# A change to a kernel

A Trainium2 kernel in Tile for eight cores. Each change is traced through the code before it is run; then its result is given, and at the end why.

## The inputs

From the reference program:

~~~python
kernel_name = 'mk_adaln_d1_jaxref_r4_e93ad5'
~~~

The reference program's inputs, by name, type and shape, before any split over the cores:

~~~text
L0_attn_x: bfloat16 [4, 1024, 256]
L0_attn_W_q: bfloat16 [256, 256]
L0_attn_b_q: bfloat16 [256]
L0_attn_W_k: bfloat16 [256, 256]
L0_attn_b_k: bfloat16 [256]
L0_attn_W_v: bfloat16 [256, 256]
L0_attn_b_v: bfloat16 [256]
L0_attn_W_o: bfloat16 [256, 256]
L0_attn_b_o: bfloat16 [256]
L0_ffn_in_proj_w: bfloat16 [768, 256]
L0_ffn_in_proj_b: bfloat16 [768]
L0_ffn_out_proj_w: bfloat16 [256, 256]
L0_ffn_out_proj_b: bfloat16 [256]
L0_ffn_ln1_g: bfloat16 [256]
L0_ffn_ln1_b: bfloat16 [256]
L0_ffn_ln2_g: bfloat16 [256]
L0_ffn_ln2_b: bfloat16 [256]
L0_ffn_wg: bfloat16 [256, 8]
L0_ffn_w1: bfloat16 [8, 256, 1024]
L0_ffn_b1: bfloat16 [8, 1024]
L0_ffn_w2: bfloat16 [8, 1024, 256]
L0_ffn_b2: bfloat16 [8, 256]
L0_c: bfloat16 [4, 256]
L0_wmod: bfloat16 [256, 1536]
~~~

## The kernel

This version passes the check below. Parts that the changes do not touch are left out, as marked.

~~~python
import numpy as np
from concourse import mybir
import concourse.bass as bass
F16 = mybir.dt.float16
BF = mybir.dt.bfloat16
F32 = mybir.dt.float32
ALU = mybir.AluOpType
ACTF = mybir.ActivationFunctionType
AX = mybir.AxisListType
LN2 = float(np.log(2.0))
def input_shard_spec():
    ab = ("core_a", "core_b")
    e8 = ("core_a", "core_b", "hbm")
    return {
        "L0_attn_x": (ab, None, None),
        "L0_attn_W_q": ("hbm", None),
        "L0_attn_W_k": ("hbm", None),
        "L0_attn_W_v": ("hbm", None),
        "L0_attn_b_q": ("hbm",),
        "L0_attn_b_v": ("hbm",),
        "L0_attn_W_o": (None, "hbm"),
        "L0_ffn_out_proj_w": (e8, None),
# ... lines 23 to 29 left out
def _tables():
    r = np.arange(128)
    i = r % 16
    th = 1.0 / 10000.0 ** ((i % 8) / 8.0)
# ... lines 34 to 36 left out
    rope = np.stack([cos, sin], 1).astype(np.float16)
    import ml_dtypes
    bf = ml_dtypes.bfloat16
    I = np.eye(128, dtype=np.float32)
    PA = np.zeros((128, 128), np.float32)
    PB = np.zeros((128, 128), np.float32)
# ... lines 43 to 77 left out
    rev = np.tile((8 - np.arange(8))[None, :], (128, 1)).astype(np.float32)
# ... lines 79 to 91 left out
def kernel(tc, ins, outs):
    nc = tc.nc
    out = outs[0]
    A = lambda n: ins["L0_attn_" + n]
    F = lambda n: ins["L0_ffn_" + n]
# ... lines 97 to 100 left out
    with es:
# ... lines 102 to 105 left out
        T = lambda shape, dt, name, tag=None: sb.tile(shape, dt, name=name, tag=tag or name)
        cnt = [0]
        BUFS = {"s": 2, "o": 1, "b0": 1, "b1": 1, "b2": 1}
        def PS(shape, dt=F32, tag="x"):
            cnt[0] += 1
            return ps.tile(shape, dt, name="ps%d" % cnt[0], tag=tag, bufs=BUFS[tag])
        LAT = 0.2
        te = {"PE": 0.0, "ACT": 0.0, "DVE": 0.0, "PL": 0.0}
        class Thread:
            def __init__(self, t=0.0, e=None):
                self.t, self.e = t, e
        th = [Thread()]
        def op(e, cost):
            x = th[0]
            s0 = max(te[e], x.t + (LAT if x.e != e else 0.0))
            te[e] = x.t = s0 + cost
            x.e = e
        def size(ap):
            n = 1
            for d in ap.shape[1:]:
                n *= d
            return n
        class Eng:
            def __init__(self, real, e):
                self.real, self.e = real, e
# ... lines 131 to 147 left out
        V, S, PL = Eng(nc.vector, "DVE"), Eng(nc.scalar, "ACT"), Eng(nc.gpsimd, "PL")
        memset_v, memset_p = nc.vector.memset, nc.gpsimd.memset
        area = [0.0]
        def mm(out, lhsT, rhs, **kw):
            n = size(rhs)
            tp = kw.get("tile_position")
            if tp is not None:
                n /= 2 if lhsT.shape[0] < 128 or lhsT.shape[1] == 64 else 4
            op("PE", max(n, 40) / 2300.0)
            area[0] += size(rhs) * lhsT.shape[0] * lhsT.shape[1] / 16384.0
            return nc.tensor.matmul(out, lhsT=lhsT, rhs=rhs, **kw)
        def tr(out, in_, ident):
            op("PE", 128 / 2300.0)
            area[0] += 128
            return nc.tensor.transpose(out, in_, ident)
        free = {"b0": 0.0, "b1": 0.0, "b2": 0.0}
        used = {}
        def bank(shape, dt=F32, hold=False):
            tag = min(free, key=lambda k: free[k])
            th[0].t = max(th[0].t, free.pop(tag))
            t = PS(shape, dt, tag)
            used[tag] = hold
            t_of[id(t)] = tag
            keepalive.append(t)
            return t
        t_of, keepalive = {}, []
        def release(t):
            tag = t_of[id(t)]
            used.pop(tag)
            free[tag] = th[0].t + LAT
        def release_step():
            for tag in [k for k, h in used.items() if not h]:
                used.pop(tag)
                free[tag] = th[0].t + LAT
        DBG = False
        warm = T([128, 512], BF, "warm")
        memset_v(warm[:], 0.0)
        S.preload_act_table_set("natural_log_exp_and_others")
        xt = T([128, 8, 256], BF, "xt")
        xv = A("x").rearrange("b (s p) d -> p (b s) d", p=128)
        dma = nc.sync.dma_start
        ccol = T([128, 2], BF, "ccol")
        bqk = T([128, 2], BF, "bqk")
        dma(out=ccol[:], in_=ins["L0_c"].rearrange("b (c p) -> p (b c)", p=128), allow_slow_non_contiguous=True)
        dma(out=xt[:, 0:2], in_=xv[:, 0:2])
        dma(out=xt[:, 2:4], in_=xv[:, 2:4])
        wmod = T([128, 2, 1536], BF, "wmod")
        wmv = ins["L0_wmod"].rearrange("(c p) o -> p c o", p=128)
        cbf = T([128, cbf_np.shape[1]], BF, "cbf")
        S.dma_start(out=cbf[:], in_=nc.inline_tensor(cbf_np, name="cbf_t")[:, :])
        S.dma_start(out=wmod[:, :, 0:512], in_=wmv[:, :, 0:512])
        wqkv = T([128, 3, 256], BF, "wqkv")
        for i, n in ((1, "W_k"), (0, "W_q"), (2, "W_v")):
            dma(out=wqkv[:, i], in_=A(n)[:, :])
        c16 = T([128, c16_np.shape[1]], F16, "c16")
        PL.dma_start(out=c16[:], in_=nc.inline_tensor(c16_np, name="c16_t")[:, :])
        PL.dma_start(out=bqk[:, 0:1], in_=A("b_q").rearrange("(c p) -> p c", p=128), allow_slow_non_contiguous=True)
        PL.dma_start(out=bqk[:, 1:2], in_=A("b_k").rearrange("(c p) -> p c", p=128), allow_slow_non_contiguous=True)
        c32 = T([128, 6], F32, "c32")
        PL.dma_start(out=c32[:], in_=nc.inline_tensor(c32_np, name="c32_t")[:, :])
        pid = PL.partition_id()
        rope = T([128, 2, 1024], F16, "rope")
        ropet = nc.inline_tensor(rope_np, name="rope_t")
        dma(out=rope[:, :, 0:512], in_=ropet[:, :, 0:512])
        dma(out=xt[:, 4:8], in_=xv[:, 4:8])
        dma(out=rope[:, :, 512:1024], in_=ropet[:, :, 512:1024])
        cbf2 = T([128, cbf2_np.shape[1]], BF, "cbf2")
        dma(out=cbf2[:], in_=nc.inline_tensor(cbf2_np, name="cbf2_t")[:, :])
        rowsB = T([32, 128], BF, "rowsB")
        rb = {}
        nrow = 0
        w1 = T([128, 2, 1024], BF, "w1")
        dma(out=w1[:], in_=F("w1").rearrange("e (c p) f -> p (e c) f", p=128))
        w2 = T([128, 8, 256], BF, "w2")
        dma(out=w2[:], in_=F("w2").rearrange("e (c p) d -> p (e c) d", p=128))
        for n, ap, k in (("eb1", F("b1"), 8), ("eb2", F("b2"), 2)):
            dma(out=rowsB[nrow:nrow + k], in_=ap.rearrange("o (c p) -> (o c) p", p=128))
            rb[n] = nrow
            nrow += k
        for n, ap, k in (("b_o", A("b_o"), 2), ("b_v", A("b_v"), 1), ("g1", F("ln1_g"), 2), ("b1n", F("ln1_b"), 2),
                         ("g2", F("ln2_g"), 2), ("b2n", F("ln2_b"), 2), ("opb", F("out_proj_b"), 2),
                         ("ipb", F("in_proj_b"), 6)):
            dma(out=rowsB[nrow:nrow + k], in_=ap.rearrange("(c p) -> c p", p=128))
            rb[n] = nrow
            nrow += k
        xsS = T([128, 8, 256], BF, "xsS")
        xsv = A("x")[0].rearrange("(g r q) d -> g q r d", g=4, r=8)
        for g in range(4):
            dma(out=xsS[32 * g:32 * g + 32], in_=xsv[g])
        dma(out=wmod[:, :, 512:1536], in_=wmv[:, :, 512:1536])
        wo = T([128, 2, 128], BF, "wo")
        dma(out=wo[:], in_=A("W_o").rearrange("(c p) d -> p c d", p=128))
        opl = T([32, 256], BF, "opl")
        dma(out=opl[:], in_=F("out_proj_w")[:, :])
        ipl = T([96, 256], BF, "ipl")
        PL.dma_start(out=ipl[0:64], in_=F("in_proj_w")[bass.ds(pid * 64, 64)])
        PL.dma_start(out=ipl[64:96], in_=F("in_proj_w")[bass.ds(pid * 32 + 512, 32)])
        isc = T([96, 1], F32, "isc")
        PL.dma_start(out=isc[:], in_=nc.inline_tensor(isc_np, name="isc_t")[bass.ds(pid, 1)].rearrange("o p -> p o"), allow_slow_non_contiguous=True)
        tabL = T([128, 2, 256], BF, "tabL")
        dma(out=tabL[:, 0], in_=F("ln1_g").rearrange("(a f) -> a f", a=1).to_broadcast([128, 256]))
        dma(out=tabL[:, 1], in_=F("ln1_b").rearrange("(a f) -> a f", a=1).to_broadcast([128, 256]))
        wg = T([128, 2, 8], BF, "wg")
        dma(out=wg[:], in_=F("wg").rearrange("(c p) e -> p c e", p=128))
        c16b = T([128, c16b_np.shape[1]], F16, "c16b")
# ... lines 253 to 255 left out
        PL.dma_start(out=ltm[:], in_=ltt[bass.ds(pid, 1)].rearrange("o p e -> p (o e)"))
        Ib = cbf[:, 0:128]
        PA, PB = cbf[:, 128:256], cbf[:, 256:384]
# ... lines 259 to 285 left out
        def wqkv_T(c):
            wp = PS([128, 5, 128], BF, "b%d" % c)
            for i, P_, k_ in ((1, PA, 2), (1, PB, 3), (0, PA, 0), (0, PB, 1), (2, Ib, 4)):
                tr(wp[:, k_], wqkv[:, i, c * 128:(c + 1) * 128], P_)
            S.copy(out=wT[:, c], in_=wp[:])
        def warmup(n):
            wps = PS([128, 512], tag="b2")
            for _ in range(n):
                mm(wps[:], lhsT=warm[:, 0:128], rhs=warm[:], start=True, stop=True)
        def rstd(mv, n, tag):
            r = wk.tile([128, n], F32, name="rstd_" + tag)
            S.activation(out=r[:], in_=mv[:, :, 1], func=ACTF.Ln, bias=epsb[:])
            S.activation(out=r[:], in_=r[:], func=ACTF.Exp, scale=-0.5)
            return r
        def neg_mr(mv, r, n, tag):
            nm = wk.tile([128, n], F32, name="nmr_" + tag)
            V.scalar_tensor_tensor(out=nm[:], in0=mv[:, :, 0], scalar=-1.0, in1=r[:], op0=ALU.mult, op1=ALU.mult)
            return nm
        QT = T([128, 1024], F16, "QT")
        KT = T([128, 1024], F16, "KT")
        KM = [T([128, 1024], F16, "KE"), T([128, 1024], F16, "KO")]
        QM = [T([128, 1024], F16, "QE"), T([128, 1024], F16, "QO")]
        hT = T([128, 2, 1024], F16, "hT")
        sqs = [T([128, 2, 512], BF, "sq0"), T([128, 2, 512], BF, "sq1")]
        abq = [[T([128, 2, 512], F16, "ab%d%d" % (c, k)) for k in range(2)] for c in range(2)]
# ... lines 311 to 313 left out
        def ln_stats(c):
            t0 = 4 * c
            st = wk.tile([128, 4, 6], F32, name="bst")
            mv = mvs[c]
            for i in range(4):
                V.bn_stats(out=st[:, i], in_=xt[:, t0 + i])
                if i:
                    V.bn_aggr(out=mv[:, i - 1], in_=st[:, i - 1])
            V.bn_aggr(out=mv[:, 3], in_=st[:, 3])
        def ln_apply(c, r, nm, eng):
            t0 = 4 * c
            for i in range(4):
                eng[i].tensor_scalar(out=xns[c][:, i], in0=xt[:, t0 + i], scalar1=r[:, i:i + 1], scalar2=nm[:, i:i + 1],
                                     op0=ALU.mult, op1=ALU.add)
        def h_trans(c, d, act, tag=None):
            tp = PS([128, 512], F16, tag) if tag else bank([128, 512], F16)
            for i in range(4):
                tr(tp[:, i * 128:(i + 1) * 128], xns[c][:, i, d * 128:(d + 1) * 128], I16)
            cs = slice(c * 512, (c + 1) * 512)
            if act:
                S.activation(out=hT[:, d, cs], in_=tp[:], func=ACTF.Identity, scale=ca1[:, d:d + 1], bias=modc[:, d:d + 1])
            else:
                V.tensor_scalar(out=hT[:, d, cs], in0=tp[:], scalar1=ca1[:, d:d + 1], scalar2=modc[:, d:d + 1], op0=ALU.mult, op1=ALU.add)
        def proj(c, qk, j, lo=0, hi=512, tag=None, act=False, sq=None, first=False):
            ab = abq[c][qk]
            cs = slice(c * 512 + lo, c * 512 + hi)
            pq = PS([128, 512], tag=tag) if tag else bank([128, 512])
            for d in range(2):
                mm(pq[:, lo:hi], lhsT=wT[:, d, 2 * qk + j], rhs=hT[:, d, cs], start=(d == 0), stop=(d == 1))
            bcol = bAB[:, 2 * qk + j:2 * qk + j + 1]
            if first:
                with Off("sqf"):
                    S.activation(out=sqs[c][:, qk, lo:hi], in_=pq[:, lo:hi], func=ACTF.Square, bias=bcol)
                sq = None
            if act:
                S.activation(out=ab[:, j, lo:hi], in_=pq[:, lo:hi], func=ACTF.Identity, bias=bcol)
            else:
                V.tensor_scalar(out=ab[:, j, lo:hi], in0=pq[:, lo:hi], scalar1=bcol, scalar2=None, op0=ALU.add)
            if sq == "act":
                S.activation(out=sqs[c][:, qk, lo:hi], in_=pq[:, lo:hi], func=ACTF.Square, bias=bcol)
            elif sq is not None:
                sq.tensor_tensor(out=sqs[c][:, qk, lo:hi], in0=ab[:, 0, lo:hi], in1=ab[:, 0, lo:hi], op=ALU.mult)
        def rot(c, qk, lo=0, hi=512):
            ab = abq[c][qk]
            cs = slice(c * 512 + lo, c * 512 + hi)
            V.tensor_tensor(out=ab[:, :, lo:hi], in0=ab[:, :, lo:hi], in1=rope[:, :, cs], op=ALU.mult)
            V.tensor_tensor(out=(KT if qk else QT)[:, cs], in0=ab[:, 0, lo:hi], in1=ab[:, 1, lo:hi], op=ALU.add)
        def knorms(c, tag=None):
            kp = PS([128, 512], tag=tag) if tag else bank([128, 512])
            mm(kp[:], lhsT=knorm, rhs=sqs[c][:, 1], start=True, stop=True)
            V.tensor_reduce(out=kmx[:, c:c + 1], in_=kp[:], axis=AX.X, op=ALU.max)
            V.tensor_scalar(out=kmc[c][:], in0=kmx[:, 0:1], scalar1=kmx[:, 1:2], scalar2=510.0, op0=ALU.max, op1=ALU.max)
        def kmask(c, e, act=False):
            cs = slice(c * 512, c * 512 + 512)
            if act:
                S.activation(out=KM[e][:, cs], in_=KT[:, cs], func=ACTF.Identity, scale=c32[:, e:e + 1], bias=c32[:, 2 + e:3 + e])
            else:
                V.tensor_scalar(out=KM[e][:, cs], in0=KT[:, cs], scalar1=c32[:, e:e + 1], scalar2=c32[:, 2 + e:3 + e],
                                op0=ALU.mult, op1=ALU.add)
        Us = [T([128, 512], F32, "U0"), T([128, 512], F32, "U1")]
        def qnorms(c, lo, hi=512, tag=None):
            qp_ = PS([128, 512], tag=tag) if tag else bank([128, 512])
            mm(qp_[:, lo:hi], lhsT=qnorm, rhs=sqs[c][:, 0, lo:hi], start=True, stop=True)
            U = Us[c]
            S.activation(out=U[:, lo:hi], in_=qp_[:, lo:hi], func=ACTF.Ln, bias=tiny[:], scale=kmc[c][:])
            S.activation(out=U[:, lo:hi], in_=U[:, lo:hi], func=ACTF.Exp, scale=0.5)
        def qshift(c, e, lo, hi=512):
            us = slice(c * 512 + lo, c * 512 + hi)
            V.scalar_tensor_tensor(out=QM[e][:, us], in0=Us[c][:, lo:hi], scalar=c32[:, 4 + e:5 + e], in1=QT[:, us],
                                   op0=ALU.mult, op1=ALU.add)
        def vproj(c, act, tag=None):
            t0 = 4 * c
            vp = PS([128, 4, 128], tag=tag) if tag else bank([128, 4, 128])
            for i in range(4):
                for d in range(2):
                    mm(vp[:, i], lhsT=hT[:, d, (t0 + i) * 128:(t0 + i + 1) * 128], rhs=wT[:, d, 4], start=(d == 0), stop=(d == 1))
            vv = vp[:].rearrange("p s (h i) -> p s h i", i=16)
            if act:
                S.copy(out=Vp[:, t0:t0 + 4, :, 0:16], in_=vv)
            else:
                V.tensor_copy(out=Vp[:, t0:t0 + 4, :, 0:16], in_=vv)
        def prep0():
# ... lines 396 to 409 left out
            for o in range(4):
                for c in range(2):
                    mm(mp[:, o:o + 1], lhsT=wmod[:, c, o * 128:(o + 1) * 128], rhs=silu[:, c:c + 1], start=(c == 0), stop=(c == 1))
            for i in range(2):
                for j, P_ in enumerate((PA, PB)):
# ... lines 415 to 421 left out
            h_trans(0, 1, True, "b1")
            ln_stats(1)
            proj(0, 1, 0, tag="b2", act=True, sq="act")
            r1n[0] = rstd(mvs[1], 4, "c")
            proj(0, 1, 1, tag="o")
            proj(0, 0, 0, 256, 512, tag="b0", act=True, sq="act")
            proj(0, 0, 1, 256, 512, tag="b1")
            nm1 = neg_mr(mvs[1], r1n[0], 4, "c")
            ln_apply(1, r1n[0], nm1, [PL, PL, PL, PL])
            rot(0, 1)
            knorms(0, tag="b2")
            kmask(0, 0, True)
            kmask(0, 1, False)
            qnorms(0, 256, tag="b0")
            rot(0, 0, 256, 512)
            qshift(0, 0, 256)
            qshift(0, 1, 256)
            vproj(0, True, tag="o")
            warmup(5)
        r1n = {}
        ev = {}
        class Off:
            def __init__(self, name):
                self.name = name
            def __enter__(self):
                self.old = th[0]
                th[0] = Thread(self.old.t, self.old.e)
            def __exit__(self, *a):
                ev[self.name] = th[0].t
                th[0] = self.old
        def dep(*names):
            th[0].t = max([th[0].t] + [ev[n] + LAT for n in names])
        def prep1():
            h_trans(1, 0, False)
            h_trans(1, 1, True)
            done.add("hT1")
            yield 1
            proj(1, 1, 0, sq="act", first=True)
            ev["sqk"] = th[0].t
            yield 1
            proj(1, 0, 0, 0, 256, sq="act", first=True)
            yield 1
            knorms(1)
            with Off("kmc"):
                pass
            yield 1
            proj(1, 0, 1, 0, 256)
            rot(1, 0, 0, 256)
            yield 1
            dep("kmc")
            qnorms(1, 0, 256)
            qshift(1, 0, 0, 256)
            qshift(1, 1, 0, 256)
            done.add("q1")
        def prep1q():
            proj(1, 0, 0, 256, 512, act=le(), sq="act")
            yield 1
            proj(1, 0, 1, 256, 512, act=le())
            rot(1, 0, 256, 512)
            yield 1
            qnorms(1, 256, 512)
            qshift(1, 0, 256)
            qshift(1, 1, 256)
            done.add("q2")
        def le():
            return te["ACT"] < te["DVE"]
        def prep1k():
            proj(1, 1, 1, act=le())
            yield 0
            rot(1, 1)
            kmask(1, 0, le())
            kmask(1, 1)
            yield 1
            vproj(1, le())
            done.add("k1")
        done = set()
        mpb = T([128, 8, 4], F32, "mpb")
        def exact_rows(tp):
            for ti in range(2):
                t = 2 * tp + ti
                md = mpad[:, ti].rearrange("p (j c) -> p j c", c=16)
                nb = (t + 2) // 2
                for j in range(4):
                    rs = slice(32 * j, 32 * j + 32)
                    for b in range(nb):
                        s0 = 256 * b
                        n = min(256, 128 * (t + 1) - s0)
                        sp = bank([128, 2, 256])
                        for k, e in enumerate((1, 0)):
                            mm(sp[:, k, 0:n], lhsT=QT[rs, t * 128:(t + 1) * 128], rhs=KM[e][rs, s0:s0 + n], start=(k == 0), stop=False,
                               tile_position=(32 * j, 0), skip_group_check=True)
                        if b == nb - 1:
                            mm(sp[:, :, n - 128:n], lhsT=Ib, rhs=m0m.unsqueeze(1).to_broadcast([128, 2, 128]), start=False, stop=True, skip_group_check=True)
                        dst = md[:, 2 * j:2 * j + 2, 0] if nb == 1 else mpb[:, 2 * j:2 * j + 2, b]
                        V.tensor_reduce(out=dst, in_=sp[:, :, 0:n], axis=AX.X, op=ALU.max, negate=True)
                        yield 1
                if nb > 1:
                    V.tensor_reduce(out=md[:, :, 0], in_=mpb[:, :, 0:nb], axis=AX.X, op=ALU.min)
            mt = bank([128, 2, 128], F16)
            for t in range(2):
                tr(mt[:, t], mpad[:, t], I16)
            us = slice(256 * tp, 256 * tp + 256)
            for e in range(2):
                V.scalar_tensor_tensor(out=QM[e][:, us], in0=mt[:].rearrange("p a b -> p (a b)"), scalar=c32[:, 2 + e:3 + e],
                                       in1=QT[:, us], op0=ALU.mult, op1=ALU.add)
        def prep_exact():
            proj(0, 0, 0, 0, 256)
            yield 1
            proj(0, 0, 1, 0, 256)
            rot(0, 0, 0, 256)
            yield 1
            yield from exact_rows(0)
            done.add("exact")
        xr = T([128, 8, 256], BF, "xr")
        msg = T([128, 512], F16, "msg")
        allM = T([128, 8, 512], F16, "allM")
        tabs = T([128, 6, 256], F16, "tabs")
        bBt, G2t, B2t, CBt, SBt, SBO = (tabs[:, k] for k in range(6))
        G1t, B1t = tabL[:, 0], tabL[:, 1]
        colB = T([128, 32], F32, "colB")
        colBh = T([128, 32], BF, "colBh")
        rowA = T([12, 8, 128], F16, "rowA")
        tabD = nc.dram_tensor("tabD", [4, 12, 128], F16)
# ... lines 545 to 549 left out
        def bc(col, n=128):
            return col.to_broadcast([128, n])
        def bcast(outs_, src, pattern, how, name=None):
            with tc.collective(replica_groups=G8, shared_outs=[outs_], sems=1) as cc:
                (r,) = cc.sems
                inc = cc.remote_dma_broadcast_einops(outs_, src, remote_sem=r, **{how: pattern})
                cc.wait_inc(r, inc, acquire=[outs_])
            if name:
                ev[name] = max(te["PL"], th[0].t) + 4.0
        def early_exchange():
            bcast(xr[:], xsS[:], "R p S c -> S p R c", "rearrange")
        def evac(out, in_):
            if te["ACT"] + (0.0 if phase[0] else 0.4) < te["DVE"]:
                S.copy(out=out, in_=in_)
            else:
                V.tensor_copy(out=out, in_=in_)
        phase = [0]
        def side_w():
            cp = bank([128, 32], BF)
            tr(cp[:, 0:nrow], rowsB[0:nrow], Ib[0:nrow, 0:nrow])
            V.tensor_copy(out=colB[:, 0:nrow], in_=cp[:, 0:nrow])
            V.tensor_copy(out=colBh[:, 0:nrow], in_=cp[:, 0:nrow])
            done.add("colB")
            yield 1
            w1T = T([128, 8, 256], BF, "w1T")
            for hf in range(2):
                tp = bank([128, 4, 256], BF)
                for f in range(4):
                    for d in range(2):
                        tr(tp[:, f, d * 128:(d + 1) * 128], w1[:, d, (hf * 4 + f) * 128:(hf * 4 + f + 1) * 128], Ib)
                evac(w1T[:, hf * 4:hf * 4 + 4], tp[:])
                yield 1
            for d in range(2):
                wp = bank([128, 256])
                for f in range(8):
                    mm(wp[:], lhsT=w1T[:, f, d * 128:(d + 1) * 128], rhs=w2[:, f], start=(f == 0), stop=(f == 7))
                evac(wsend[:, 256 * d:256 * d + 256], wp[:])
                yield 1
            bp = bank([128, 2])
            for d in range(2):
                for f in range(8):
                    mm(bp[:, d:d + 1], lhsT=w2[:, f, d * 128:(d + 1) * 128], rhs=colBh[:, rb["eb1"] + f:rb["eb1"] + f + 1],
                       start=(f == 0), stop=(f == 7))
            V.tensor_tensor(out=wsend[:, 512:514], in0=bp[:], in1=colB[:, rb["eb2"]:rb["eb2"] + 2], op=ALU.add)
            bcast(wall[:], wsend[:], "R p f -> S p R f", "repeat", "wall")
            yield 1
            dep("wall")
            yield 1
            bt = bank([8, 2, 128], F16)
            for c in range(2):
                tr(bt[:, c], wall[:, :, 512 + c], I16)
            V.tensor_copy(out=b12r[:], in_=bt[:].rearrange("p a b -> p (a b)"))
            done.add("wall")
        def side_m():
            mp = bank([128, 8])
            for o in range(8):
                for c in range(2):
                    mm(mp[:, o:o + 1], lhsT=wmod[:, c, (o + 4) * 128:(o + 5) * 128], rhs=silu[:, c:c + 1], start=(c == 0), stop=(c == 1))
            V.tensor_copy(out=modB[:], in_=mp[:])
            yield 0
            ga = T([128, 2, 2], F32, "ga")
            lo, ge = T([128, 2, 2], F32, "lo"), T([128, 2, 2], F32, "ge")
            src = modB[:].rearrange("p (a b) -> p a b", b=2)[:, 0::3]
            PL.tensor_scalar(out=lo[:], in0=src, scalar1=-0.25, scalar2=None, op0=ALU.min)
            PL.tensor_scalar(out=ga[:], in0=src, scalar1=0.25, scalar2=None, op0=ALU.max)
            PL.tensor_scalar(out=ge[:], in0=src, scalar1=0.0, scalar2=None, op0=ALU.is_ge)
            PL.tensor_tensor(out=ga[:], in0=ga[:], in1=lo[:], op=ALU.subtract)
            PL.tensor_tensor(out=ga[:], in0=ga[:], in1=ge[:], op=ALU.mult)
            PL.tensor_tensor(out=ga[:], in0=ga[:], in1=lo[:], op=ALU.add)
            wos = T([128, 2, 128], F16, "wos")
            for o in range(2):
                PL.tensor_scalar(out=wos[:, o], in0=wo[:, o], scalar1=ga[:, 0, o:o + 1], scalar2=None, op0=ALU.mult)
            ips, ops = T([96, 256], F16, "ips"), T([32, 256], F16, "ops")
            PL.tensor_scalar(out=ips[:], in0=ipl[:], scalar1=isc[:], scalar2=None, op0=ALU.mult)
            PL.tensor_copy(out=ops[:], in_=opl[:])
            R = T([128, 12], F16, "R")
            for k, (a_, n) in enumerate(((0, "b_o"), (1, "g2"), (1, "b2n"))):
                PL.tensor_tensor(out=R[:, 2 * k:2 * k + 2], in0=ga[:, a_], in1=colB[:, rb[n]:rb[n] + 2], op=ALU.mult)
            PL.tensor_scalar(out=R[:, 6:8], in0=modB[:, 4:6], scalar1=1.0, scalar2=None, op0=ALU.add)
            PL.tensor_copy(out=R[:, 8:10], in_=modB[:, 2:4])
            PL.tensor_tensor(out=R[:, 10:12], in0=modB[:, 2:4], in1=colB[:, rb["opb"]:rb["opb"] + 2], op=ALU.add)
            PL.tensor_scalar(out=bq2[:], in0=colB[:, rb["ipb"]:rb["ipb"] + 2], scalar1=0.125, scalar2=None, op0=ALU.mult)
            yield 1
            tp = bank([128, 512], F16)
            for d in range(2):
                tr(tp[:, 96 * d:96 * d + 96], ips[:, 128 * d:128 * d + 128], I16[0:96, 0:96])
                tr(tp[:, 192 + 32 * d:224 + 32 * d], ops[:, 128 * d:128 * d + 128], I16[0:32, 0:32])
                tr(tp[:, 256 + 128 * d:384 + 128 * d], wos[:, d], I16)
            evac(msg[:], tp[:])
            bcast(allM[:], msg[:], "R p f -> S p R f", "repeat", "msg")
            yield 1
            rp = bank([12, 128], F16)
            tr(rp[:], R[:], I16)
            rowS = T([12, 128], F16, "rowS")
            evac(rowS[:], rp[:])
            bcast(rowA[:], rowS[:], "R p f -> S p R f", "repeat", "rows")
            nc.sync.dma_start(out=tabD[:].rearrange("l k f -> k l f"), in_=rowA[:, 0::2])
            for l in range(4):
                nc.sync.dma_start(out=tabs[32 * l:32 * l + 32].rearrange("p k f -> p (k f)"),
                                  in_=tabD[l].rearrange("k f -> (k f)").rearrange("(a f) -> a f", a=1).to_broadcast([32, 1536]))
            ev["tabs"] = ev["rows"] + 4.0
            done.add("side")
        OT = T([128, 1024], F16, "OT")
        OA = [T([128, 8, 32], F16, "OA%d" % g) for g in range(4)]
        OD = {}
        class Pair:
            def __init__(self, t0, st):
                self.t0, self.st = t0, st
                t1 = t0 + 256
                self.w = t1 - max(t0, 128 * st)
                self.q0 = t1 - self.w
                diag = 128 * st >= t0
                self.pre, self.post = diag and t0 == 0, diag and t0 != 0
                self.first, self.last = st == 0, st == t1 // 128 - 1
                self.S, self.P = [None, None], [None, None]
            def scores(self, k):
                Sx = self.S[k] = PS([128, 2, 2, 256], tag="s")
                for e in range(2):
                    for j in (2 * k, 2 * k + 1):
                        rs = slice(32 * j, 32 * j + 32)
                        mm(Sx[:, j % 2, e, 0:self.w], lhsT=KM[e][rs, self.st * 128:(self.st + 1) * 128], rhs=QM[e][rs, self.q0:self.q0 + self.w],
                           start=(e == 0 or not self.pre), stop=not self.pre, tile_position=(32 * j, 0), skip_group_check=True)
                if self.pre:
                    for j in range(2):
                        mm(Sx[:, j, :, 0:128], lhsT=Ib, rhs=caus.unsqueeze(1).to_broadcast([128, 2, 128]), start=False, stop=True, skip_group_check=True)
            def exp(self, k):
                w = self.w
                P_ = self.P[k] = pp.tile([128, 2, 2, w], BF, name="P")
                S.activation(out=P_[:].rearrange("p a b c -> p (a b) c"), in_=self.S[k][:, :, :, 0:w].rearrange("p a b c -> p (a b) c"),
                             func=ACTF.Exp, scale=0.25)
                if self.post:
                    with Off("mask"):
                        pd = P_[:, :, :, 0:128].rearrange("p a b c -> p (a b) c")
                        V.tensor_tensor(out=pd, in0=pd, in1=tri01.unsqueeze(1).to_broadcast([128, 4, 128]), op=ALU.mult)
            def pv(self):
                if self.first:
                    OD[self.t0] = PS([128, 2, 256], F32, "o")
                od = OD[self.t0]
                for e in range(2):
                    for j in range(4):
                        mm(od[32 * j:32 * j + 32, e, 256 - self.w:256], lhsT=Vp[:, self.st, 2 * j + e],
                           rhs=self.P[j // 2][:, j % 2, e], start=(self.first and e == 0), stop=self.last,
                           tile_position=(0, 32 * j), skip_group_check=True)
        def norm(t0):
            g = t0 // 256
            tt = wk.tile([128, 2, 8, 32], F32, name="tt")
            rc = wk.tile([128, 2, 8], F32, name="rc")
            on = wk.tile([128, 8, 2, 16], F16, name="on")
            V.transpose(out=tt[:].rearrange("p a b c -> p (a b c)"), in_=OD[t0][:].rearrange("p a b -> p (a b)"))
            V.tensor_scalar(out=rc[:], in0=tt[:, :, :, 16], scalar1=1e-36, scalar2=None, op0=ALU.max)
            if t0:
                V.tensor_reduce(out=dmn[:, g:g + 1], in_=rc[:].rearrange("p a b -> p (a b)"), axis=AX.X, op=ALU.min)
            V.reciprocal(out=rc[:], in_=rc[:])
            for e in range(2):
                V.tensor_tensor(out=on[:, :, e], in0=tt[:, e, :, 0:16], in1=rc[:, e].unsqueeze(2).to_broadcast([128, 8, 16]), op=ALU.mult)
            V.transpose(out=OT[:, t0:t0 + 256], in_=on[:].rearrange("p a b c -> p (a b c)"))
            V.tensor_scalar(out=OT[:, t0:t0 + 256], in0=OT[:, t0:t0 + 256], scalar1=colB[:, rb["b_v"]:rb["b_v"] + 1], scalar2=None, op0=ALU.add)
            bcast(OA[g][:], OT[:, t0:t0 + 256].rearrange("p (s c) -> p s c", s=8), "R p S c -> S p R c", "rearrange", "OA%d" % g)
            done.add("OA%d" % g)
        class Fill:
            def __init__(self):
                self.q = []
            def add(self, gen, ok=None, need=1, t=0.0, low=False):
                self.q.append([gen, ok, need, Thread(t), low])
            def run(self, n):
                gen, ok, need, t, low = self.q[n]
                old = th[0]
                th[0] = t
                r = next(gen, "end")
                release_step()
                th[0] = old
                if r == "end":
                    self.q.pop(n)
                else:
                    self.q[n][2] = 1 if r is None else r
            def able(self, n):
                gen, ok, need, t, low = self.q[n]
                return need <= len(free) and (ok is None or ok())
            def wait(self, n):
                need, t = self.q[n][2:4]
                f = sorted(free.values())
                return max([t.t] + ([f[need - 1]] if need else [])) + LAT - te["PE"]
            def step(self, slack=0.15):
                for n in range(len(self.q)):
                    if self.able(n) and self.wait(n) <= slack and not (self.q[n][4] and te["DVE"] > te["PE"] + 0.6):
                        self.run(n)
                        return True
                return False
            def force(self):
                c = [(self.wait(n), n) for n in range(len(self.q)) if self.able(n)]
                assert c, [(x[0].__name__, x[2]) for x in self.q]
                w, n = c[0]
                t0 = te["PE"]
                while not phase[0] and te["PE"] < t0 + w - 0.3 and dummy(256):
                    pass
                self.run(n)
            def until(self, *labels):
                while not all(l in done for l in labels):
                    if not self.step():
                        self.force()
        def dummy(n):
            if not free:
                return False
            tag = min(free, key=lambda k: free[k])
            if free[tag] > te["PE"]:
                return False
            t = PS([128, 512], F32, tag)
            th[0] = Thread(te["PE"], "PE")
            mm(t[:, 0:n], lhsT=warm[:, 0:128], rhs=warm[:, 0:n], start=True, stop=True)
            free[tag] = te["PE"] + LAT
            return True
        def attention(chunks, fill, need):
            pairs = [Pair(t0, st) for t0 in chunks for st in range((t0 + 256) // 128)]
            tiles = [(i, k) for i in range(len(pairs)) for k in range(2)]
            ends = {-2: 0.0, -1: 0.0}
            def scores(n):
                i, k = tiles[n]
                if k == 0:
                    fill.until(*need.get((pairs[i].t0, pairs[i].st), ()))
                th[0] = Thread(ends[n - 2], "ACT")
                pairs[i].scores(k)
                return th[0].t
            a0 = area[0]
            def quota(n):
                return a0 + 1600 * ends[n]
            rdy = scores(0)
            pend = None
            for n, (i, k) in enumerate(tiles):
                p = pairs[i]
                th[0] = Thread(rdy, "PE")
                p.exp(k)
                ends[n] = th[0].t
                if pend is not None and k == 0:
                    th[0] = Thread(te["PE"] - 0.3, "PE")
                    norm(pend)
                    pend = None
                if n + 1 < len(tiles):
                    rdy = scores(n + 1)
                if k == 1 and i > 0:
                    th[0] = Thread(ends[n - 2], "ACT")
                    pairs[i - 1].pv()
                    if pairs[i - 1].last:
                        pend = pairs[i - 1].t0
                if DBG:
                    print("W", n, round(ends[n], 1), round(area[0] - a0 - 1600 * ends[n]), tiles[n], {k: round(v, 1) for k, v in te.items()}, [(x[0].__name__, round(x[3].t, 1)) for x in fill.q][:7])
                while te["PE"] < ends[n] - 0.1 and area[0] < quota(n) and (fill.step() or (te["PE"] < ends[n] - 0.3 and dummy(256))):
                    pass
            th[0] = Thread(ends[len(tiles) - 1], "ACT")
            pairs[-1].pv()
            norm(pairs[-1].t0)
        y1k = T([128, 4, 256], F16, "y1k")
        y1T = T([128, 4, 2, 128], F16, "y1T")
# ... lines 802 to 804 left out
        ohT = T([8, 4, 128], F16, "ohT")
        s2b = {}
        def s2t(g, name, shape, dt):
            if (g, name) not in s2b:
                s2b[g, name] = T(shape, dt, "%s_%d" % (name, g))
            return s2b[g, name]
        def stage2(g):
            t = lambda name, shape, dt: s2t(g, name, shape, dt)
            dep("OA%d" % g, "msg", "tabs")
            yield 1
            if "x1s" not in s2b:
                s2b["x1s"] = T([128, 4, 256], F32, "x1s", "w1T")
            x1s = s2b["x1s"]
            X = bank([128, 256], hold=True)
            mm(X[:], lhsT=I16, rhs=bBt, start=True, stop=False, skip_group_check=True)
            for k in range(3):
                for l in range(4):
                    mm(X[32 * l:32 * l + 32, :], lhsT=Ib[:, 32 * g:32 * g + 32] if k == 0 else OA[g][:, 2 * l + k - 1],
                       rhs=xr[:, 2 * l] if k == 0 else allM[:, 2 * l + k - 1, 256:512], start=False, stop=(k == 2), tile_position=(0, 32 * l), skip_group_check=True)
            st, mv = t("st", [128, 6], F32), t("mv", [128, 1, 2], F32)
            V.bn_stats(out=st[:], in_=X[:])
# ... lines 826 to 833 left out
            h2, hmO = t("h2", [128, 256], F16), t("hmO", [128, 256], F16)
            with Off("hmO%d" % g):
                PL.tensor_tensor(out=hmO[:], in0=hm[:], in1=SBO, op=ALU.add)
            V.tensor_tensor(out=h2[:], in0=hm[:], in1=SBt, op=ALU.add)
            with Off("x1s%d" % g):
                V.tensor_tensor(out=x1s[:, g], in0=X[:], in1=B2t, op=ALU.add)
            release(X)
            yield 1
# ... lines 842 to 894 left out
            PT = t("PT", [128, 2, 2, 128], F16)
# ... lines 896 to 905 left out
            Y = bank([128, 256], hold=True)
# ... lines 907 to 923 left out
                V.tensor_scalar(out=y1T[:, g, c], in0=tp[:, c], scalar1=colB[:, rb["g1"] + c:rb["g1"] + c + 1],
                                scalar2=colB[:, rb["b1n"] + c:rb["b1n"] + c + 1], op0=ALU.mult, op1=ALU.add)
# ... lines 926 to 942 left out
        ohd = nc.dram_tensor("ohd", [4, 1024], F16)
        def moe(g, k):
            t = lambda name, shape, dt: s2t(g, name, shape, dt)
            dlt, ex, gs = t("dlt", [128, 8], F32), t("ex", [128, 8], F32), t("gs", [128, 1], F32)
            th[0].t = te["DVE"]
            ot_ = bank([8, 128], F16)
            tr(ot_[:], oh[:, g], I16)
            V.tensor_copy(out=ohT[:, g], in_=ot_[:])
            yield 0
            with Off("gate%d" % g):
                S.activation(out=ex[:], in_=dlt[:], func=ACTF.Exp, accum_out=gs[:])
                V.reciprocal(out=gate[:, g:g + 1], in_=gs[:])
            if k is not None:
                nc.sync.dma_start(out=ohd[g].rearrange("(e t) -> e t", e=8), in_=ohT[:, g])
                nc.sync.dma_start(out=Gs[k][:].rearrange("p e t -> p (e t)"), in_=ohd[g].rearrange("(a f) -> a f", a=1).to_broadcast([128, 1024]))
                th[0].t += 5.0
                yield 0
            for hf in range(2):
                if k is not None:
                    G = Gs[k][:, 4 * hf:4 * hf + 4]
                else:
                    yield 1
                    G = bank([128, 4, 128])
                    for e in range(4):
                        mm(G[:, e], lhsT=bc(oh[:, g, 4 * hf + e:4 * hf + e + 1]), rhs=I16, start=True, stop=True)
                    G = G[:]
                V.tensor_tensor(out=ym[:, g, 4 * hf:4 * hf + 4], in0=y1T[:, g].unsqueeze(1).to_broadcast([128, 4, 2, 128]),
                                in1=G.unsqueeze(2).to_broadcast([128, 4, 2, 128]), op=ALU.mult)
                if k is not None:
                    yield 0
            done.add("ym%d" % g)
        ET = mybir.EngineType
# ... lines 975 to 981 left out
        def counts():
            V.tensor_reduce(out=dmm[:], in_=dmn[:], axis=AX.X, op=ALU.min)
            V.tensor_scalar(out=fl8[:], in0=dmm[:].to_broadcast([128, 8]), scalar1=3e-30, scalar2=None, op0=ALU.is_lt)
            cn = bank([32, 8])
            for g in range(4):
                mm(cn[:], lhsT=cind[:, g], rhs=oh[:, g], start=(g == 0), stop=False)
            mm(cn[:], lhsT=cind[:, 4], rhs=fl8[:], start=False, stop=True)
            V.tensor_copy(out=cntS[:], in_=cn[:])
            bcast(call[:], cntS[:], "R p f -> S p R f", "repeat", "call")
            release_step()
        def zmm(Z, order):
            for g in order:
                while "ym%d" % g not in done:
                    yield "wait"
                for e in range(8):
                    for c in range(2):
                        mm(Z[:, g], lhsT=ym[:, g, e, c], rhs=wall[:, e, c * 256:(c + 1) * 256], start=(e == 0 and c == 0), stop=False)
                    if e % 2:
                        yield 0
                mm(Z[:, g], lhsT=ohT[:, g], rhs=b12r[:], start=False, stop=True)
            done.add("Z")
        def keep(first):
            B = PS([128, 4, 8], tag="o")
# ... lines 1005 to 1022 left out
        ORD = (1, 2, 0, 3)
        def final(Z, kg):
# ... lines 1025 to 1027 left out
            def p1(g):
                st, mv = s2t(g, "st", [128, 6], F32), s2t(g, "mv", [128, 1, 2], F32)
                V.scalar_tensor_tensor(out=z[:, g], in0=Z[:, g], scalar=kg[:, g:g + 1], in1=y1k[:, g], op0=ALU.mult, op1=ALU.add)
                V.bn_stats(out=st[:], in_=z[:, g])
                V.bn_aggr(out=mv[:, 0], in_=st[:])
                r = s2t(g, "zr", [128, 1], F32)
                S.activation(out=r[:], in_=mv[:, :, 1], func=ACTF.Ln, bias=epsb[:])
                S.activation(out=r[:], in_=r[:], func=ACTF.Exp, scale=-0.5)
                zr[g] = (mv, r)
            def p2(g):
                mv, r = zr[g]
                nm = s2t(g, "znm", [128, 1], F32)
                V.scalar_tensor_tensor(out=nm[:], in0=mv[:, :, 0], scalar=-1.0, in1=r[:], op0=ALU.mult, op1=ALU.mult)
                S.activation(out=zn[:, g], in_=z[:, g], func=ACTF.Identity, scale=r[:], bias=nm[:])
            def p3(g):
                V.tensor_tensor(out=zn[:, g], in0=zn[:, g], in1=G2t, op=ALU.mult)
                V.tensor_tensor(out=res[:, g], in0=zn[:, g], in1=s2b["x1s"][:, g], op=ALU.add)
            p1(ORD[0])
            for i in range(4):
# ... lines 1047 to 1052 left out
        def gather():
            oo = T([128, 8, 4, 256], BF, "oo", "ym")
            ov = out.rearrange("b (g r q) f -> g b q r f", g=4, r=8)
            with tc.collective(replica_groups=G8, shared_outs=[oo[:]], sems=4) as cc:
                inc = {}
                for k, g in enumerate(ORD):
# ... lines 1059 to 1061 left out
            for k, g in enumerate(ORD):
                for l in range(4):
                    (nc.sync if l % 2 else nc.scalar).dma_start(out=ov[g, l], in_=oo[32 * l:32 * l + 32, :, g])
        with tc.manual_schedule(engines={ET.PE, ET.Activation, ET.DVE}):
            prep0()
            early_exchange()
            for k in te:
                te[k] = 0.0
            for k in free:
                free[k] = 0.0
            has = lambda *l: (lambda: all(x in done for x in l))
            fill = Fill()
            fill.add(prep1())
            fill.add(prep1k(), has("q1"))
            fill.add(prep_exact(), has("q1"))
            fill.add(prep1q(), has("k1"))
            fill.add(side_w(), has("q1"), t=3.0, low=True)
            fill.add(side_m(), has("colB"), t=6.0, low=True)
            for g in (1, 2, 0):
                fill.add(stage2(g), has("side", "OA%d" % g))
                fill.add(moe(g, {1: 0, 2: 1, 0: 0}[g]), has("oh%d" % g))
            attention((256, 512, 0, 768), fill, {(512, 0): ("q1",), (512, 4): ("k1",), (0, 0): ("exact",), (768, 0): ("q2",)})
            phase[0] = 1
            if DBG:
                print("SIM", te)
            fill.q.insert(0, [stage2(3), has("side"), 1, Thread(), False])
            Z = PS([128, 4, 256], tag="s")
            zg = zmm(Z, ORD)
            fill.add(moe(3, None), has("oh3"))
            zlive = [True]
            def zstep():
                if not zlive[0] or "wall" not in done:
                    return False
                n0 = cnt_mm[0]
                old = th[0]
                th[0] = Thread()
                r = next(zg, "end")
                th[0] = old
                if r == "end":
                    zlive[0] = False
                return r != "wait"
            cnt_mm = [0]
            def go(*labels):
                while not all(l in done for l in labels):
                    if not fill.step() and not zstep():
                        fill.force()
            go("oh0", "oh1", "oh2", "oh3")
            th[0] = Thread(te["DVE"], "DVE")
            counts()
            while fill.q:
# ... lines 1112 to 1120 left out
~~~

## The check

Each version is built for the chip and then run in the instruction-level simulator with its race detector on. The run must end, and the outputs must be finite and agree with the reference within bounds. A version can fail by a data race, a semaphore race, a deadlock, NaN or inf, wrong values, a read of memory that it has not written, or a refusal by the build. The simulator fills memory that was never written with NaN and refuses most reads of bytes that still belong to an earlier tile. Tile gives a tile its slot at its first write; tiles of one tag take their slots in the order in which the code first writes them, while other ready work may be reordered; a deadlock over slots is found when the kernel is built. The race detector takes semaphore waits and drains, with what follows from them, as order. Queue order serves between TensorE's matmuls and transposes, except in the row-tile case below; on another engine it does not order a compute instruction's write after an earlier compute instruction's read, whatever the distance. It also counts as data races, when nothing orders them, two engines on one PSUM bank and 32-partition quadrant, reads included; two matmuls from different row tiles of one tiling mode into one bank and quadrant; and two Pool instructions in which different Q7 cores both read or both write the same 16 partitions, the cores being counted from each operand's start partition. A wait on an engine's compute instruction covers its earlier compute instructions. Most reads of SBUF or PSUM bytes last written under another tensor's name are refused, padding included.

## Change 1, to the kernel above

~~~diff
--- before.py
+++ after.py
@@ -353,11 +353,15 @@
                 S.activation(out=sqs[c][:, qk, lo:hi], in_=pq[:, lo:hi], func=ACTF.Square, bias=bcol)
             elif sq is not None:
                 sq.tensor_tensor(out=sqs[c][:, qk, lo:hi], in0=ab[:, 0, lo:hi], in1=ab[:, 0, lo:hi], op=ALU.mult)
-        def rot(c, qk, lo=0, hi=512):
+        def rot(c, qk, lo=0, hi=512, eng=None):
+            eng = eng or V
             ab = abq[c][qk]
             cs = slice(c * 512 + lo, c * 512 + hi)
-            V.tensor_tensor(out=ab[:, :, lo:hi], in0=ab[:, :, lo:hi], in1=rope[:, :, cs], op=ALU.mult)
-            V.tensor_tensor(out=(KT if qk else QT)[:, cs], in0=ab[:, 0, lo:hi], in1=ab[:, 1, lo:hi], op=ALU.add)
+            eng.tensor_tensor(out=ab[:, :, lo:hi], in0=ab[:, :, lo:hi], in1=rope[:, :, cs], op=ALU.mult)
+            eng.tensor_tensor(out=(KT if qk else QT)[:, cs], in0=ab[:, 0, lo:hi], in1=ab[:, 1, lo:hi], op=ALU.add)
+        def rot_half(c, qk, j, eng):
+            cs = slice(c * 512, c * 512 + 512)
+            eng.tensor_tensor(out=abq[c][qk][:, j], in0=abq[c][qk][:, j], in1=rope[:, j, cs], op=ALU.mult)
         def knorms(c, tag=None):
             kp = PS([128, 512], tag=tag) if tag else bank([128, 512])
             mm(kp[:], lhsT=knorm, rhs=sqs[c][:, 1], start=True, stop=True)
@@ -457,7 +461,8 @@
             done.add("hT1")
             yield 1
             proj(1, 1, 0, sq="act", first=True)
-            ev["sqk"] = th[0].t
+            with Off("kj0"):
+                rot_half(1, 1, 0, PL)
             yield 1
             proj(1, 0, 0, 0, 256, sq="act", first=True)
             yield 1
@@ -477,7 +482,7 @@
             proj(1, 0, 0, 256, 512, act=le(), sq="act")
             yield 1
             proj(1, 0, 1, 256, 512, act=le())
-            rot(1, 0, 256, 512)
+            rot(1, 0, 256, 512, PL)
             yield 1
             qnorms(1, 256, 512)
             qshift(1, 0, 256)
@@ -488,7 +493,9 @@
         def prep1k():
             proj(1, 1, 1, act=le())
             yield 0
-            rot(1, 1)
+            rot_half(1, 1, 1, V)
+            dep("kj0")
+            V.tensor_tensor(out=KT[:, 512:1024], in0=abq[1][1][:, 0], in1=abq[1][1][:, 1], op=ALU.add)
             kmask(1, 0, le())
             kmask(1, 1)
             yield 1
@@ -525,10 +532,10 @@
                 V.scalar_tensor_tensor(out=QM[e][:, us], in0=mt[:].rearrange("p a b -> p (a b)"), scalar=c32[:, 2 + e:3 + e],
                                        in1=QT[:, us], op0=ALU.mult, op1=ALU.add)
         def prep_exact():
-            proj(0, 0, 0, 0, 256)
-            yield 1
-            proj(0, 0, 1, 0, 256)
-            rot(0, 0, 0, 256)
+            proj(0, 0, 0, 0, 256, act=le())
+            yield 1
+            proj(0, 0, 1, 0, 256, act=le())
+            rot(0, 0, 0, 256, PL)
             yield 1
             yield from exact_rows(0)
             done.add("exact")
@@ -564,13 +571,14 @@
             else:
                 V.tensor_copy(out=out, in_=in_)
         phase = [0]
-        def side_w():
+        def side_c():
             cp = bank([128, 32], BF)
             tr(cp[:, 0:nrow], rowsB[0:nrow], Ib[0:nrow, 0:nrow])
             V.tensor_copy(out=colB[:, 0:nrow], in_=cp[:, 0:nrow])
             V.tensor_copy(out=colBh[:, 0:nrow], in_=cp[:, 0:nrow])
             done.add("colB")
             yield 1
+        def side_w():
             w1T = T([128, 8, 256], BF, "w1T")
             for hf in range(2):
                 tp = bank([128, 4, 256], BF)
@@ -662,8 +670,10 @@
                 self.pre, self.post = diag and t0 == 0, diag and t0 != 0
                 self.first, self.last = st == 0, st == t1 // 128 - 1
                 self.S, self.P = [None, None], [None, None]
-            def scores(self, k):
+            def scores(self, k, extra=0):
                 Sx = self.S[k] = PS([128, 2, 2, 256], tag="s")
+                if extra >= 128:
+                    mm(Sx[:, 0].rearrange("p a b -> p (a b)")[:, 0:extra], lhsT=warm[:, 0:128], rhs=warm[:, 0:extra], start=True, stop=True, skip_group_check=True)
                 for e in range(2):
                     for j in (2 * k, 2 * k + 1):
                         rs = slice(32 * j, 32 * j + 32)
@@ -701,7 +711,7 @@
                 V.tensor_reduce(out=dmn[:, g:g + 1], in_=rc[:].rearrange("p a b -> p (a b)"), axis=AX.X, op=ALU.min)
             V.reciprocal(out=rc[:], in_=rc[:])
             for e in range(2):
-                V.tensor_tensor(out=on[:, :, e], in0=tt[:, e, :, 0:16], in1=rc[:, e].unsqueeze(2).to_broadcast([128, 8, 16]), op=ALU.mult)
+                PL.tensor_tensor(out=on[:, :, e], in0=tt[:, e, :, 0:16], in1=rc[:, e].unsqueeze(2).to_broadcast([128, 8, 16]), op=ALU.mult)
             V.transpose(out=OT[:, t0:t0 + 256], in_=on[:].rearrange("p a b c -> p (a b c)"))
             V.tensor_scalar(out=OT[:, t0:t0 + 256], in0=OT[:, t0:t0 + 256], scalar1=colB[:, rb["b_v"]:rb["b_v"] + 1], scalar2=None, op0=ALU.add)
             bcast(OA[g][:], OT[:, t0:t0 + 256].rearrange("p (s c) -> p s c", s=8), "R p S c -> S p R c", "rearrange", "OA%d" % g)
@@ -731,7 +741,7 @@
                 return max([t.t] + ([f[need - 1]] if need else [])) + LAT - te["PE"]
             def step(self, slack=0.15):
                 for n in range(len(self.q)):
-                    if self.able(n) and self.wait(n) <= slack and not (self.q[n][4] and te["DVE"] > te["PE"] + 0.6):
+                    if self.able(n) and self.wait(n) <= slack and not (self.q[n][4] and te["DVE"] > te["PE"] + 0.4):
                         self.run(n)
                         return True
                 return False
@@ -762,12 +772,15 @@
             pairs = [Pair(t0, st) for t0 in chunks for st in range((t0 + 256) // 128)]
             tiles = [(i, k) for i in range(len(pairs)) for k in range(2)]
             ends = {-2: 0.0, -1: 0.0}
+            la = [area[0] - 600]
             def scores(n):
                 i, k = tiles[n]
                 if k == 0:
                     fill.until(*need.get((pairs[i].t0, pairs[i].st), ()))
                 th[0] = Thread(ends[n - 2], "ACT")
-                pairs[i].scores(k)
+                lack = 1050 - (area[0] - la[0])
+                pairs[i].scores(k, int(min(512, max(0, lack))) // 64 * 64)
+                la[0] = area[0]
                 return th[0].t
             a0 = area[0]
             def quota(n):
@@ -813,7 +826,7 @@
             dep("OA%d" % g, "msg", "tabs")
             yield 1
             if "x1s" not in s2b:
-                s2b["x1s"] = T([128, 4, 256], F32, "x1s", "w1T")
+                s2b["x1s"] = T([128, 4, 256], F32, "x1s", "wmod")
             x1s = s2b["x1s"]
             X = bank([128, 256], hold=True)
             mm(X[:], lhsT=I16, rhs=bBt, start=True, stop=False, skip_group_check=True)
@@ -1072,11 +1085,12 @@
             has = lambda *l: (lambda: all(x in done for x in l))
             fill = Fill()
             fill.add(prep1())
-            fill.add(prep1k(), has("q1"))
-            fill.add(prep_exact(), has("q1"))
+            fill.add(prep1k(), has("hT1"), low=True)
+            fill.add(side_c(), t=3.0, low=True)
+            fill.add(side_m(), has("colB"), t=5.0, low=True)
+            fill.add(prep_exact(), low=True)
             fill.add(prep1q(), has("k1"))
-            fill.add(side_w(), has("q1"), t=3.0, low=True)
-            fill.add(side_m(), has("colB"), t=6.0, low=True)
+            fill.add(side_w(), has("q1", "colB"), t=3.0, low=True)
             for g in (1, 2, 0):
                 fill.add(stage2(g), has("side", "OA%d" % g))
                 fill.add(moe(g, {1: 0, 2: 1, 0: 0}[g]), has("oh%d" % g))
~~~

### Trace

1. The diff, in order.
   - `rot` gains `eng`; `rot_half` multiplies one half of `abq[c][qk]` by `rope[:, j, cs]`.
   - `prep1` drops `ev["sqk"]` and multiplies `abq[1][1][:, 0]` on Pool under `Off("kj0")`.
   - `prep1q` rotates `QT[:, 768:1024]` on Pool.
   - `prep1k` multiplies half 1 on VectorE, calls `dep("kj0")`, and adds into `KT[:, 512:1024]`.
   - `prep_exact` may evacuate on ScalarE and rotates columns 0:256 on Pool.
   - `side_c` is split from `side_w`; it writes `colB` and `colBh`.
   - `scores` gains an extra matmul into `Sx[:, 0]`, tag `s`; `attention` sizes it with `la`.
   - `norm` moves the two `on` multiplies to Pool.
   - `step` changes 0.6 to 0.4.
   - `x1s` moves from tag `w1T` to `wmod`.
   - The fill list changes order and conditions.

2. Pool operands. `rot` reads `abq` (F16 SBUF), `rope` (F16 SBUF) and writes `QT`. `norm` reads `tt` and `rc` (`wk` tiles, F32) and writes `on`. The Trainium skill's PSUM page says GpSimd cannot touch PSUM; does any of these reach it? `OD[t0]` is read only by `V.transpose` into `tt`, and `proj` evacuates `pq` by ScalarE or VectorE before the rotation. All operands start at partition 0 and span 128, so core k always owns partitions 16k to 16k+15. No two cores share a group.

3. Cross-engine order on those bytes. In `prep1`, `V.tensor_scalar(out=ab[:, j, lo:hi]...)` writes `abq[1][1][:, 0]`, then Pool rewrites it in place, then VectorE in `prep1k` reads it for `KT`. Each pair is a tracked access to a named tile, so Tile places the semaphore. The early Square, `first=True`, reads `pq` and not `ab`, so Pool's rewrite cannot spoil `sqs`. In `prep1q` and `prep_exact` the Square likewise reads `pq` or is absent.

4. Can `prep1k` run its add before `prep1` wrote half 0? Its condition is now `has("hT1")`, set at the end of `prep1`'s first step. If its second step came first, `dep("kj0")` would look up a missing key and `ab[:, 0]` would be unwritten.
   - After step one, `prep1` has t at the end of its ScalarE evacuation, say T, and needs one bank. `prep1k` starts at t=0 and the third bank has been free, so its first step, `proj(1, 1, 1)`, may overtake. That step writes `ab[:, 1]` alone, which is harmless.
   - Its second step, `yield 0`, needs its own evacuation finished: PE time, LAT and one VectorE or ScalarE pass later. Those engines have just served `h_trans(1, ...)`, so this time lies past T as a rule.
   - `step` scans from n=0, so `prep1` is tried first whenever its wait is within 0.15. `force` takes `c[0]`, which is `prep1` while a bank is free, and these steps hold none across a yield.
   The simulated costs sit in left-out lines (`__getattr__`), so the margin is not computable, but the ordering favours `prep1`.

5. The extra matmul. `Sx` is [128, 2, 2, 256] F32, 4096 bytes, two banks; `Sx[:, 0]` flattened is 512 columns, exactly the first bank. First trip: `la` is `area - 600`, lack = 1050 - 600 = 450, rounded to 448. Second trip: nothing intervenes unless fill ran, so lack = 1050, capped at 512. With enough fill, lack is at most 0 and no matmul is added. The maximum of 512 fits one bank.

6. Do its written-bits harm the scores? For a pair with `pre` false, every score matmul has start=True; e=0 clears the bank's bits and overwrites, e=1 clears again and overwrites columns 256 onward, and data stays. For `pre` (t0=0, st 0 and 1), e=0 has start=True, which clears the whole bank on the four quadrants, including bits left by the warm matmul; e=1 with start=False then finds clear bits and overwrites. The `caus` matmul adds on set bits as intended. The filler's zeros never mix in.

7. Is it a row-tile conflict? The filler contracts all 128 rows with no `tile_position`, so it is not another row tile of the 32-row mode; both later writes in that bank use the same j. The `caus` matmul already mixes a full-array write with tiled ones. The Trainium skill says matmuls start and complete in program order. Slot reuse after `exp` waits on ScalarE through the tile release, now attached to the filler as first writer.

8. `x1s` in `wmod`. Sizes: `wmod` 2·1536·2 = 6144 bytes, `x1s` 4·256·4 = 4096, so the slot does not grow. Readers of `wmod` are `prep0` and `side_m`'s `mp` loop. `stage2` needs "side", which `side_m` adds at its end, so every printed reader is traced before `V.tensor_tensor(out=x1s[:, g]...)`. That write waits only on earlier work: no cycle. The move also frees `side_w` to run after a `stage2`, since `w1T` no longer shares with `x1s`. Each `x1s[:, g]` is written before `p3` reads it. Whether a left-out tile also names tag "wmod" cannot be seen.

9. `colB` before `norm`. `norm` reads `colB[:, rb["b_v"]...]`. Chunk 256 has four pairs; `pv` of its last comes at i=4, k=1, and `norm(256)` at i=5, k=0, the eleventh tile. `side_c` is third in the list, t=3.0, low, with no condition. It must win one step within about ten tiles of some one microsecond each. The 0.4 limit holds it back when VectorE lags, yet rotations and `on` multiplies left VectorE, and `side_c` no longer waits for "q1". It should be traced in time; nothing forces it.

10. Other users of `colB`: `side_m` needs "colB"; `stage2` needs "side"; `side_w` needs "q1" and "colB", and reads `colBh` and `colB` after `side_c`. `prep_exact` without "q1" reads `hT` chunk 0 and `KM[e]` columns 0:256; `kmask(0, 0)` and `kmask(0, 1)` in `prep0` wrote those. Its `QM[:, 0:256]` is guarded by "exact" before pair (0, 0).

11. Waits and collectives. `zstep` still tests "wall", and `go` falls back to `force`, so a late `side_w` finishes. `bcast` order changes (msg and rows before wall) identically on all eight cores, each with its own tile and semaphore. Pool rotations may sit behind a `wait_inc`, but that wait depends on other cores' earlier sends and on nothing placed after it. `ev["sqk"]` has no printed reader.

12. Weighing. No certain fault emerges. The riskiest new access is `prep1k`'s read of `abq[1][1][:, 0]`; the queue order in `step`, with `prep1` first, and prep1k's later second step close it in all likelihood. Next come `colB` before `norm(256)` and an unseen user of tag "wmod". The version is forecast to pass.

Verdict before the run: it passes the check (chance of passing: 77 in 100).

### Result

The version read memory that it had not written, or went out of bounds.

~~~text
concourse.bass_interp.WorkerFailure: Worker process crashed during simulation: 3 (exit code 1), 5 (exit code 1), 8 (exit code 1)
Worker 3 raised RuntimeError: Attempt to read data for sbuf tensor colB_221 (id: 67) accessed memory that's uninitialized
(The other workers' errors are in this exception's `raised`, and on stderr.)
~~~

## Trying a fix

Step 9 names the fault. Worker 3's uninitialized `colB_221` is the `colB` that `norm(256)` reads at the eleventh tile, unguarded, while `side_c` is still queued. The other printed readers wait for "colB" or "side". `scores(10)`, pair (512, 1), is the last gate before it.

~~~diff
--- before.py
+++ after.py
@@ -1095,5 +1095,5 @@
                 fill.add(stage2(g), has("side", "OA%d" % g))
                 fill.add(moe(g, {1: 0, 2: 1, 0: 0}[g]), has("oh%d" % g))
-            attention((256, 512, 0, 768), fill, {(512, 0): ("q1",), (512, 4): ("k1",), (0, 0): ("exact",), (768, 0): ("q2",)})
+            attention((256, 512, 0, 768), fill, {(512, 0): ("q1",), (512, 1): ("colB",), (512, 4): ("k1",), (0, 0): ("exact",), (768, 0): ("q2",)})
             phase[0] = 1
             if DBG:
~~~

`scores(10)` is called at tile 9, before `pend` becomes 256, so `fill.until("colB")` traces both copies ahead of `norm(256)` at tile 10. "q1" is done by then, so `force` can at most run `prep1k` steps first and then `side_c`, which needs one free bank. No memory is added. What remains is a fault that the crash hid, such as a left-out user of tag "wmod" or the new fill order. Chance of passing: 80 in 100.

The patched version passed the check.

The run bears out the reader and the missing gate: with "colB" demanded at pair (512, 1), the check passes, though the patched version was not run on a chip. The message names the tensor and not the chunk, so that it was `norm(256)` and not a later `norm` is inferred; the gate comes before them all. The patch cures the fault, and the change stays whole. It gives up only the freedom to trace `side_c` after that pair, and `until` may run `prep1k` steps, or other ready fill steps through `step()`, ahead of it. An `until` on "colB" just before `norm(pend)` is another place; it was not tried.

## Why change 1 failed

The code traced the read of `colB` in `norm` before the writes in `side_c`, so the read had no earlier write to wait for. The engine costs that decide this order sit in left-out lines, so the lateness comes from the message and the passing patch, not from a count. Tile's tracking orders the accesses it is given and moves no write in front of them. The passing kernel has the same ungated read in `norm`; only its schedule, with `side_w` traced early enough, protected it.

A chip would be harmed as well (not run): in that order the bias is whatever bytes SBUF holds.

The trace in hindsight. Step 9 reached the right read and went wrong in closing it: "It should be traced in time; nothing forces it." The second half is true and names the kernel's fault; the first was assumed from "about ten tiles of some one microsecond each", a figure no printed line gives.

The printed code showed that the `need` table holds only "q1", "k1", "exact" and "q2", and that only "q1", at pair (512, 0), is demanded before that `norm`. Step 9 also left out `area[0] < quota(n)`. Step 5 sized the added matmul without noting that it goes through `mm`, which adds to `area[0]` and so leaves less room for `fill.step()`.

Step 9 counted relief on VectorE and placed `side_c` third, but did not weigh that `prep1k`, now eligible from "hT1", is tried before it. Step 12 then ranked the `prep1k` read above this one, though `prep1` at least stands first in the queue there.

Apart from the cause, step 11 is loose in saying that Pool rotations may sit behind a `wait_inc`: as called here it holds no engine itself.

To carry over. When a change re-queues work that a cost model places, list every reader of what that work writes and require a label or an earlier traced write for each. A read whose order rests only on simulated times is an open risk, not a closed step.
